# A change to a kernel

A Trainium2 kernel in raw Bass. Each change is traced through the code before it is run; then its result is given, and at the end why.

## The inputs

From the reference program:

~~~python
kernel_name = 'mk_adaln_d1_jaxref_r4_f00bca'
_drawn_inputs = setup_inputs
def setup_inputs(seed: int=0):
    np.random.seed(seed)
    _w = jnp.asarray
    def _L0_attn_setup():
        import jax, jax.numpy as jnp
        import numpy as np
        EPS = 1e-08
        def _combine(c1, c2):
            a1, b1 = c1
            a2, b2 = c2
            return (a1 * a2, a2 * b1 + b2)
        key = jax.random.key(seed)
        ks = jax.random.split(key, 5)
        B, S, D = (4, 512, 256)
        H = 2 * D
        x = jax.random.normal(ks[0], (B, S, D), dtype=jnp.float32)
        rms_scale = jnp.ones((D,), dtype=jnp.float32)
        split_scale = jax.random.uniform(ks[1], (D,), dtype=jnp.float32)
        W_K = jax.random.normal(ks[2], (D, H), dtype=jnp.float32) * D ** (-0.5)
        W_ugg = jax.random.normal(ks[3], (D, 3 * H), dtype=jnp.float32) * D ** (-0.5)
        W_out = jax.random.normal(ks[4], (H, D), dtype=jnp.float32) * H ** (-0.5)
        return {'x': x, 'rms_scale': rms_scale, 'split_scale': split_scale, 'W_K': W_K, 'W_ugg': W_ugg, 'W_out': W_out}
    _L0_attn_in = _L0_attn_setup()
    def _L0_ffn_setup():
        import jax, jax.numpy as jnp
        import numpy as np
        N_EMBED = 256
        FFN_HIDDEN = 1024
        NUM_EXPERTS = 8
        TOP_K = 2
        key = jax.random.key(seed)
        ks = jax.random.split(key, 8)
        d, f, E = (N_EMBED, FFN_HIDDEN, NUM_EXPERTS)
        s_d = 1.0 / np.sqrt(d)
        s_f = 1.0 / np.sqrt(f)
        return {'x': jax.random.normal(ks[0], (2, 512, d), dtype=jnp.float32), 'Wg': jax.random.uniform(ks[1], (d, E), jnp.float32, -s_d, s_d), 'bg': jax.random.uniform(ks[2], (E,), jnp.float32, -s_d, s_d), 'W1': jax.random.uniform(ks[3], (E, d, f), jnp.float32, -s_d, s_d), 'b1': jax.random.uniform(ks[4], (E, f), jnp.float32, -s_d, s_d), 'W2': jax.random.uniform(ks[5], (E, f, d), jnp.float32, -s_f, s_f), 'b2': jax.random.uniform(ks[6], (E, d), jnp.float32, -s_f, s_f)}
    _L0_ffn_in = _L0_ffn_setup()
    _L0_c = _w((lambda *s: np.random.randn(*s).astype(np.float32) * 0.05)(4, 256))
    _L0_wmod = _w((lambda *s: np.random.randn(*s).astype(np.float32) * 0.05)(256, 6 * 256) * 256 ** (-0.5))
    _d = {'L0_attn_x': _L0_attn_in['x'], 'L0_attn_rms_scale': _L0_attn_in['rms_scale'], 'L0_attn_split_scale': _L0_attn_in['split_scale'], 'L0_attn_W_K': _L0_attn_in['W_K'], 'L0_attn_W_ugg': _L0_attn_in['W_ugg'], 'L0_attn_W_out': _L0_attn_in['W_out'], 'L0_ffn_Wg': _L0_ffn_in['Wg'], 'L0_ffn_bg': _L0_ffn_in['bg'], 'L0_ffn_W1': _L0_ffn_in['W1'], 'L0_ffn_b1': _L0_ffn_in['b1'], 'L0_ffn_W2': _L0_ffn_in['W2'], 'L0_ffn_b2': _L0_ffn_in['b2'], 'L0_c': _L0_c, 'L0_wmod': _L0_wmod}
    _x0 = _d['L0_attn_x']
    _d['L0_attn_x'] = jax.random.normal(jax.random.fold_in(jax.random.key(seed), 1), (4, 1024, 256), dtype=_x0.dtype)
    del _x0
    return _d
def setup_inputs(seed=0):
    import zlib
    import numpy as np
    out = dict(_drawn_inputs(seed))
    spreads = {'L0_attn_rms_scale': (1.0, 0.6)}
    factors = {'L0_attn_split_scale': 4.433,
     'L0_attn_W_K': 8.0,
     'L0_ffn_bg': 8.0,
     'L0_ffn_b1': 25.42,
     'L0_ffn_b2': 8.0}
    for name, (base, spread) in spreads.items():
        noise = np.random.default_rng([zlib.crc32(name.encode()), seed]).standard_normal(out[name].shape)
        drawn = base * np.exp(spread * noise) if base else spread * noise
        out[name] = jnp.asarray(drawn.astype(out[name].dtype))
    for name, factor in factors.items():
        out[name] = (out[name] * factor).astype(out[name].dtype)
    return out
~~~

## The kernel

This version passes the check below. Parts that the changes do not touch are left out, as marked.

~~~python
from contextlib import ExitStack
import concourse.bass as bass
from concourse import mybir
F32 = mybir.dt.float32
F32R = mybir.dt.float32r
BF16 = mybir.dt.bfloat16
I32 = mybir.dt.int32
ALU = mybir.AluOpType
ACT = mybir.ActivationFunctionType
AX = mybir.AxisListType.X
D = 256
H = 512
E = 8
# ... lines 14 to 18 left out
DW = D + MW
NG = 8
NB = 4
TOK = NG * T
CAP = TOK
MAGIC = 0x5F3759DF
KINDS = (("k_ready", 0), ("in_gated", 2), ("scanned", 1), ("o_gated", 3))
X_LOADED = ("x_loaded0", "x_loaded1", "x_loaded2")
SEMAPHORES = (
    "x_loaded0", "x_loaded1", "x_loaded2", "wk_loaded", "wugg_loaded", "wout_loaded", "wmod_loaded", "wmod2_loaded",
    "vec_loaded", "gate_loaded", "b2_loaded", "const_made", "iota_made", "vec_turned", "vec_copied", "c_sigmoid",
    "c_silu", "scale_made", "mod_made", "mod0_copied", "mod_copied", "mod_guarded", "mod_written", "mod_loaded0",
    "mod_loaded1", "mod_loaded2", "zero_made", "pads_zeroed", "w_high", "w_low", "wout_gated", "b1_copied",
    "x_stats", "x_scaled", "h_ready", "h_squared", "rms_ready", "xn_ready", "xn_turned", "xn_high", "xn_low",
    "hx_ready", "main_done", "in_gated", "k_ready", "out_gated", "u_gated", "w_ready", "scanned",
    "o_gated", "projected", "x2_ready", "x2_stored0", "x2_stored1",
    "x2_summed", "x2_mean", "x2_squared", "x2_stats", "x2_scaled", "x2_scaled_last", "h2_ready", "h2_ready_last", "h2_turned", "h2t_copied", "logits_done",
    "chosen", "ranked", "ranks_read", "places_ready", "sent0", "sent1", "sent2", "counted", "late_ready",
    "total_counted", "counts_ready", "gate_diff", "gate_sigmoid", "weights_ready", "pad_places", "pads_sent0",
    "pads_sent1", "few_ready", "pads_done", "meta_made", "meta_copied", "gb_loaded", "tick_pool", "tick_sp",
    "raw_loaded0", "raw_loaded1", "split_high1", "split_high2", "split_low1", "split_low2", "rows_loaded",
    "rows_turned", "rows_high", "rows_low", "layer1_done", "gelu_done", "hidden_low", "layer2_done", "y_taken",
    "y_ready", "y_sent0", "y_sent1", "dve_a", "dve_b", "dve_c", "act_own", "pool_own",
)
def build(nc, x, rms, split, W_K, W_ugg, W_out, Wg, bg, W1, b1, W2, b2, c, wmod, out):
# ... lines 44 to 50 left out
    with ExitStack() as ctx:
        def sb(stack, name, shape, dt=F32):
            return stack.enter_context(nc.sbuf_tensor(name, shape, dt))
        h2all = sb(ctx, "h2all", [128, 4 * NG, DW])
# ... lines 55 to 57 left out
        ident = sb(ctx, "ident", [128, 128])
        upper = sb(ctx, "upper", [128, 128], BF16)
        ones = sb(ctx, "ones", [128, 128], BF16)
        zcol = sb(ctx, "zcol", [128, 1])
# ... lines 62 to 69 left out
        iof = sb(ctx, "iof", [128, 210])
# ... lines 71 to 84 left out
        selb = sb(ctx, "selb", [128, 4, E], BF16)
        csum = sb(ctx, "csum", [128, E], BF16)
# ... lines 87 to 93 left out
        nf = sb(ctx, "nf", [128, 2, E])
        few = sb(ctx, "few", [128, 1], I32)
        gl = sb(ctx, "gl", [128, 1])
        lateint = sb(ctx, "lateint", [1, 1], I32)
        ncmp = sb(ctx, "ncmp", [128, 2, E, 14])
# ... lines 99 to 104 stand in the diff
        yb = [ctx.enter_context(nc.psum_tensor(f"yb{i}", [128, 512], F32)) for i in range(2)]
        with ExitStack() as p1:
            WH = sb(p1, "WH", [128, 2, 2048], F32R)
# ... lines 108 to 146 left out
        b2b = x2f.rearrange("p (e d) -> p e d", e=E)
# ... lines 148 to 156 left out
        thr = iof[:, 64:176].rearrange("p (e m) -> p e m", e=E)
# ... lines 158 to 161 left out
        S = {name: ctx.enter_context(nc.semaphore("s_" + name)) for name in SEMAPHORES}
        own = {"dve_a": 0, "dve_b": 0, "dve_c": 0, "act_own": 0, "pool_own": 0}
        def past(e, name, n):
            if n > 0:
                e.wait_ge(S[name], n)
        def bc(ap, j):
            return ap.unsqueeze(1).to_broadcast([128, j, ap.shape[-1]])
        def link(e, ins, name):
            own[name] += 1
            ins.then_inc(S[name], 1)
            e.wait_ge(S[name], own[name])
        def lk(e, ins, name):
            own[name] += 1
            n = own[name]
            ins.then_inc(S[name], 1)
            yield
            e.wait_ge(S[name], n)
        def weave(*chains):
            live = list(chains)
            while live:
                for chain in list(live):
                    if next(chain, "done") == "done":
                        live.remove(chain)
        def mod(b, n):
            return mb[:, b % 3, n * D:(n + 1) * D]
# ... lines 187 to 201 left out
        def split_low(e, n, q):
            r = slice(q * 512, (q + 1) * 512)
            e.wait_ge(S["split_high1" if q < 4 else "split_high2"], 4 * n + q % 4 + 1)
            e.tensor_tensor(SL[n % 2][:, r], wraw[n % 2][:, r], SH[n % 2][:, r].bitcast(F32), ALU.subtract)\
                .then_inc(S["split_low1" if q < 5 else "split_low2"], 1)
        def split_done(e, n):
            e.wait_ge(S["split_low1"], 5 * (n + 1))
            e.wait_ge(S["split_low2"], 3 * (n + 1))
        def counts_of(e):
            rs = [e.alloc_register(f"counts{h}") for h in range(2)]
            for h in range(2):
                e.reg_load(rs[h], kpk[0:1, h:h + 1])
            return rs
# ... lines 215 to 244 left out
        def sp_program(e):
# ... lines 246 to 254 left out
            e.dma_start(vrow[0:64, :], b1.rearrange("e (f p) -> (e f) p", p=128)).then_inc(S["vec_loaded"], 16)
            e.dma_start(vrow[64:66, :], rms.rearrange("(c p) -> c p", p=128)).then_inc(S["vec_loaded"], 16)
            e.dma_start(vrow[66:68, :], split.rearrange("(c p) -> c p", p=128)).then_inc(S["vec_loaded"], 16)
            e.dma_start(vrow[68:76, :], c.rearrange("b (c p) -> (b c) p", p=128)).then_inc(S["vec_loaded"], 16)
# ... lines 259 to 265 left out
            e.dma_start(wg[:, :, :], Wg.rearrange("(c p) n -> p c n", p=128)).then_inc(S["gate_loaded"], 16)
            e.dma_start(bgb[:, :], bg.partition_broadcast(128)).then_inc(S["gate_loaded"], 16)
# ... lines 268 to 272 left out
            e.dma_start(mb[:, 0, 2 * D:6 * D], modd[0, 2 * D:6 * D].partition_broadcast(128))\
                .then_inc(S["mod_loaded0"], 16)
            for b in range(1, 3):
                e.dma_start(mb[:, b, :], modd[b, :].partition_broadcast(128)).then_inc(S[f"mod_loaded{b}"], 16)
# ... lines 277 to 282 left out
            def store_x2(g):
                e.wait_ge(S["x2_ready"], g + 1)
                e.dma_start(rows(out_rows, g), x2b[:, g % 2, :, :]).then_inc(S[f"x2_stored{g % 2}"], 16)
            for g in range(NG):
                if g == 3:
                    e.wait_ge(S["h2_ready"], 2)
                    e.dma_start(mb[:, 0, :], modd[3, :].partition_broadcast(128)).then_inc(S["mod_loaded0"], 16)
                if g + 3 < NG:
                    e.wait_ge(S["hx_ready"], g + 1)
# ... lines 292 to 307 stand in the diff
                due("rows_turned", 2)
                due("meta_copied", 1)
# ... lines 310 to 318 left out
            with e.If_ne(r_late, 0):
                e.wait_ge(S["sent2"], 16 * 8 * 2)
                e.wait_ge(S["counts_ready"], 1)
# ... lines 322 to 324 left out
            for n in range(E):
# ... lines 326 to 333 left out
                    e.reg_add(r_pos, r_pos, 128)
                    return Xd[bass.ds(e.snap(r_at, min_val=0, max_val=E * CAP - 128), 128), :]
# ... lines 336 to 341 stand in the diff
                        split_done(e, n)
                        load_w1(n + 2)
                if n == 0:
# ... lines 345 to 350 stand in the diff
                if n + 2 < E:
                    load_w2(n + 2)
            load(lambda j: Xd[0:128, :])
        def pool_program(e):
            e.memset(ident[:, :], 0.0).then_inc(S["const_made"], 1)
            e.memset(upper[:, :], 1.0).then_inc(S["const_made"], 1)
            e.memset(ones[:, :], 1.0).then_inc(S["const_made"], 1)
            e.memset(zcol[:, :], 0.0).then_inc(S["const_made"], 1)
            e.wait_ge(S["const_made"], 4)
            e.affine_select(out=ident[:, :], in_=ident[:, :], compare_op=ALU.not_equal, fill=1.0, base=0,
                            pattern=[[-1, 128]], channel_multiplier=1).then_inc(S["const_made"], 1)
            e.affine_select(out=upper[:, :], in_=upper[:, :], compare_op=ALU.is_gt, fill=0.0, base=0,
                            pattern=[[1, 128]], channel_multiplier=-1).then_inc(S["const_made"], 1)
            e.memset(csum[:, :], 0.0).then_inc(S["const_made"], 1)
            e.memset(zfill, 0.0).then_inc(S["zero_made"], 1)
            e.iota(ioi[:, 0:32].rearrange("p (j e) -> p j e", j=4), [[0, 4], [1, E]], base=-8,
                   channel_multiplier=0).then_inc(S["iota_made"], 1)
            e.iota(ioi[:, 32:64].rearrange("p (j e) -> p j e", j=4), [[0, 4], [CAP, E]], base=0,
                   channel_multiplier=0).then_inc(S["iota_made"], 1)
            e.iota(ioi[:, 64:176].rearrange("p (e m) -> p e m", e=E), [[0, E], [TE, 14]], base=2 * TE,
                   channel_multiplier=0).then_inc(S["iota_made"], 1)
            e.iota(ioi[:, 176:178], [[128, 2]], base=-127, channel_multiplier=1).then_inc(S["iota_made"], 1)
            e.iota(ioi[:, 180:196].rearrange("p (j e) -> p j e", j=2), [[128, 2], [256, E]], base=E * CAP,
                   channel_multiplier=1).then_inc(S["iota_made"], 1)
            for i in range(E // 2):
                e.memset(p32[:, :, i], float(32 ** i)).then_inc(S["iota_made"], 1)
            e.iota(ioi[:, 178:180], [[128, 2]], base=0, channel_multiplier=0).then_inc(S["iota_made"], 1)
# ... lines 378 to 382 left out
            e.wait_ge(S["vec_copied"], 1)
            e.tensor_tensor(sv[:, :], vT[:, 64:66], vT[:, 66:68], ALU.mult).then_inc(S["scale_made"], 1)
            e.wait_ge(S["c_sigmoid"], 1)
            e.tensor_tensor(scT[:, :, :].rearrange("p c b -> p b c"), vT[:, 68:76].rearrange("p (b c) -> p b c", b=NB),
                            sgc[:, :].rearrange("p (b c) -> p b c", b=NB), ALU.mult).then_inc(S["c_silu"], 1)
            e.wait_ge(S["iota_made"], 6 + E // 2)
            e.tensor_copy(iof[:, 0:196], ioi[:, 0:196]).then_inc(S["iota_made"], 1)
            def token_columns():
                e.wait_ge(S["mod_made"], 5)
                e.wait_ge(S["pads_zeroed"], 16 * E)
                e.memset(h2all[:, :, D + 6:D + 8], 0.0).then_inc(S["meta_made"], 1)
# ... lines 394 to 397 left out
            def ln1_modulate(g):
# ... lines 399 to 406 left out
                e.tensor_tensor(hg, hg, bc(mod(b, 0), 4), ALU.add).then_inc(S["h_ready"], 1)
# ... lines 408 to 421 left out
            def ln2_modulate(g):
                b = g // 2
                e.wait_ge(S["x2_scaled"], g + 1)
                hv = h2all[:, 4 * g:4 * g + 4, 0:D]
                link(e, e.tensor_tensor(hv, hv, bc(mod(b, 4), 4), ALU.mult), "pool_own")
                e.tensor_tensor(hv, hv, bc(mod(b, 3), 4), ALU.add).then_inc(S["h2_ready"], 1)
            def send(g, half):
# ... lines 429 to 433 left out
                for j in range(4 * g + 2 * half, 4 * g + 2 * half + 2):
                    for p in (pos[:, 0, :], pos[:, 1, :]):
                        e.indirect_dma_start(out=Xd, out_offset=bass.IndirectOffsetOnAxis(ap=p[:, j:j + 1], axis=0),
                                             in_=h2all[:, j, :], in_offset=None).then_inc(S[name], 16)
            for g in range(NG):
# ... lines 439 to 455 left out
                    pads_put(e, 0)
                if g >= 2:
# ... lines 458 to 465 stand in the diff
            send(g, 1)
            rl, due = counter(e, "pool", ("y_ready", "meta_copied", "y_sent0", "y_sent1", "gb_loaded"))
            e.wait_ge(S["counts_ready"], 2)
            ks = counts_of(e)
# ... lines 470 to 479 left out
            e.wait_ge(S["x2_stored0"], 16 * (NG // 2))
            e.wait_ge(S["x2_stored1"], 16 * (NG // 2))
# ... lines 482 to 484 left out
            e.wait_ge(S["few_ready"], 1)
            r_few = e.alloc_register("pool_few")
            e.reg_load(r_few, few[0:1, 0:1])
# ... lines 488 to 492 left out
            for n in range(E):
                def tile(first, parts):
                    if first and n + 1 < E:
# ... lines 496 to 515 left out
        def act_program(e):
# ... lines 517 to 538 left out
            def ln1_xn(g):
                e.wait_ge(S["rms_ready"], g + 1)
                past(e, "xn_turned", 2 * g)
# ... lines 542 to 544 left out
            def xn_high(g):
                for k in range(2):
                    e.wait_ge(S["xn_turned"], 2 * g + k + 1)
                    past(e, "main_done", 16 * (g - 1))
                    e.activation(xh[:, g % 2, k, :], tp[k][:, :], ACT.Copy).then_inc(S["xn_high"], 1)
            def gates_in(g, hc):
                n = 4 * g + hc
                past(e, "scanned", n - 3)
                past(e, "k_ready", n - 3)
                link(e, e.activation(kb[:, hc, 0:1], kb[:, hc, T:T + 1] if g % 2 else zcol[:, :], ACT.Copy), "act_own")
# ... lines 555 to 557 left out
                past(e, "u_gated", n - 1)
# ... lines 559 to 563 left out
            def ln2_square(g):
                e.wait_ge(S["x2_mean"], g + 1)
                e.wait_ge(S["x2_ready"], g + 1)
                past(e, "x2_squared", g)
                for j in range(4):
                    i = e.activation(sqk[:, j, :], x2b[:, g % 2, j, :], ACT.Square, bias=sm2[:, 1, j:j + 1],
                                     accum_out=sm2[:, 2, j:j + 1])
                i.then_inc(S["x2_squared"], 1)
# ... lines 572 to 578 stand in the diff
            def h2t_copy(g):
                past(e, "logits_done", g)
                for k in range(2):
                    e.wait_ge(S["h2_turned"], 2 * g + k + 1)
                    e.activation(h2T[:, k, :], tp[k][:, :], ACT.Copy).then_inc(S["h2t_copied"], 1)
            def gate_sigmoid(g):
                e.wait_ge(S["gate_diff"], g + 1)
                past(e, "weights_ready", g)
                e.activation(sgw[:, :, :], exw[:, :, :], ACT.Sigmoid).then_inc(S["gate_sigmoid"], 1)
            e.wait_ge(S["const_made"], 4)
            e.activation(gl[:, :], zcol[:, :], ACT.Sigmoid)
            e.wait_ge(S["vec_turned"], 1)
            e.activation(vT[:, :], tp[0][:, 0:76], ACT.Copy).then_inc(S["vec_copied"], 1)
            e.wait_ge(S["vec_copied"], 1)
            e.activation(sgc[:, :], vT[:, 68:76], ACT.Sigmoid).then_inc(S["c_sigmoid"], 1)
# ... lines 594 to 604 left out
            for g in range(NG):
# ... lines 606 to 628 left out
                else:
                    ln2_scale(g - 1)
# ... lines 631 to 636 left out
            g = NG - 1
            h2t_copy(g - 1)
# ... lines 639 to 647 stand in the diff
                    due("rows_turned", 1)
                    e.activation(fh[:, k, :], tp[k][:, 0:TE], ACT.Copy).then_inc(S["rows_high"], 1)
# ... lines 650 to 658 stand in the diff
                    c_ = slice(0, 128 * parts)
                    for f in range(NF):
# ... lines 661 to 664 left out
                        e.activation(h32[:, f % 2, c_], mm[f % 4][:, c_], ACT.Gelu_apprx_tanh, bias=bias)
                        e.activation(hh[:, f, c_], mm[f % 4][:, c_], ACT.Gelu_apprx_tanh, bias=bias)\
                            .then_inc(S["gelu_done"], 1)
# ... lines 668 to 673 stand in the diff
                n = 4 * g + hc
                e.wait_ge(S["xn_low"], 2 * g + 2)
# ... lines 676 to 679 left out
                for q in range(2 * part, 2 * part + 2):
                    emptied, kind = KINDS[q]
                    past(e, emptied, n)
# ... lines 683 to 691 left out
            def turn_xn(g):
                e.wait_ge(S["xn_ready"], g + 1)
                e.wait_ge(S["vec_copied"], 1)
                past(e, "xn_low", 2 * g)
                past(e, "ranks_read", g - 2)
                for k in range(2):
                    for j in range(4):
                        i = e.transpose(tp[k][:, j * 128:(j + 1) * 128], xnb[:, j, k * 128:(k + 1) * 128], ident[:, :])
                    i.then_inc(S["xn_turned"], 1)
            def project(g, hc):
# ... lines 702 to 704 left out
                if hc == 0:
                    past(e, "x2_ready", g)
                for j in range(4):
                    i = e.matmul(yb[j // 2][:, (j % 2) * D:(j % 2 + 1) * D], og[:, n % 2, j * 128:(j + 1) * 128],
                                 wog[:, (g // 2) % 2, hc, :], start=(hc == 0 and j % 2 == 0), stop=(hc == 3),
                                 skip_group_check=True)
# ... lines 711 to 721 stand in the diff
            def logits(g):
                e.wait_ge(S["h2t_copied"], 2 * g + 2)
                e.wait_ge(S["gate_loaded"], 32)
# ... lines 725 to 732 left out
                i.then_inc(S["logits_done"], 1)
            def rank(g):
                e.wait_ge(S["chosen"], g + 1)
                past(e, "counted", g)
                e.wait_ge(S["const_made"], 7)
                flat = selb[:, :, :].rearrange("p j e -> p (j e)")
                if g >= NG - 2:
                    e.wait_ge(S["in_gated"], 4 * NG)
                    e.wait_ge(S["ranks_read"], g)
                o = at_places(g)
                e.matmul(o, upper[:, :], flat, start=True, stop=False, skip_group_check=True)
                for q in range(1, 4):
                    e.matmul(o[:, E * q:4 * E], ones[:, :], flat[:, 0:E * (4 - q)], start=False, stop=False,
                             skip_group_check=True)
                e.matmul(o, ones[:, :], bc(csum[:, :], 4), start=False, stop=True,
                         skip_group_check=True).then_inc(S["ranked"], 1)
            e.wait_ge(S["const_made"], 6)
            e.wait_ge(S["vec_loaded"], 64)
            e.transpose(tp[0][:, 0:76], vrow[:, :], ident[0:76, 0:76]).then_inc(S["vec_turned"], 1)
# ... lines 752 to 766 left out
            for g in range(NG):
# ... lines 768 to 778 left out
                if g >= 2:
                    rank(g - 2)
# ... lines 781 to 787 left out
                    turn_h2(g - 1)
                project(g, 2)
# ... lines 790 to 801 stand in the diff
                for k in range(2):
                    for j in range(2):
                        i = e.transpose(tp[k][:, j * 128:(j + 1) * 128], xin[:, j, k * 128:(k + 1) * 128], ident[:, :])
# ... lines 805 to 808 left out
            ks = []
            for n in range(E):
# ... lines 811 to 817 stand in the diff
                        for t, (a, b) in enumerate(((w1h, fh), (w1h, fl), (w1l, fh))):
                            i = e.matmul(mm[f % 4][:, 0:TE], a[:, k, f * 128:(f + 1) * 128], b[:, k, :],
                                         start=(k == 0 and t == 0), stop=(k == 1 and t == 2))
                    i.then_inc(S["layer1_done"], 1)
                def layer2(f, parts):
# ... lines 823 to 825 left out
                    for j in range(parts):
                        for t, (a, b) in enumerate(((hh, w2h), (hh, w2l), (hl, w2h))):
                            i = e.matmul(yb[0][:, j * D:(j + 1) * D], a[:, f, j * 128:(j + 1) * 128], b[:, f, :],
                                         start=(f == 0 and j == 0 and t == 0), stop=(f == NF - 1 and t == 2),
                                         skip_group_check=True)
                    i.then_inc(S["layer2_done"], 1)
                def tile(first, parts):
# ... lines 833 to 838 stand in the diff
                    if first and n == 0:
                        e.wait_ge(S["counts_ready"], 2)
                        ks.extend(counts_of(e))
# ... lines 842 to 844 left out
                tiles(e, ks, n, tile)
        def dve_program(e):
            def rsqrt(v, y, a):
                yield from lk(e, e.tensor_scalar(a.bitcast(I32), v.bitcast(I32), 1, None, ALU.logical_shift_right), "dve_a")
                yield from lk(e, e.tensor_scalar(y.bitcast(I32), a.bitcast(I32), -1, MAGIC, ALU.mult, ALU.add), "dve_a")
                for _ in range(3):
                    yield from lk(e, e.tensor_tensor(a, y, y, ALU.mult), "dve_a")
                    yield from lk(e, e.scalar_tensor_tensor(a, a, -0.5, v, ALU.mult, ALU.mult), "dve_a")
                    yield from lk(e, e.scalar_tensor_tensor(y, a, 1.5, y, ALU.add, ALU.mult), "dve_a")
            def moments(src, q, y, free, free_n, ready):
                for j in range(4):
                    i = e.bn_stats(bst[:, q, j, :], src[:, j, :])
                yield from lk(e, i, "dve_a")
                for j in range(4):
                    i = e.bn_aggr(mv[:, q, j, :], bst[:, q, j, :])
                yield from lk(e, i, "dve_a")
                v, a = nt[:, 2 * q, :], nt[:, 2 * q + 1, :]
                yield from lk(e, e.tensor_scalar(v, mv[:, q, :, 1], 1e-5, None, ALU.add), "dve_a")
                past(e, free, free_n)
# ... lines 864 to 872 left out
                yield from lk(e, e.tensor_scalar(v, ss[:, g % 2, :], 1.0 / D, 1e-34, ALU.mult, ALU.max), "dve_a")
                yield from rsqrt(v, y, a)
                yield from lk(e, e.tensor_tensor(d, v, y, ALU.mult), "dve_a")
                yield from lk(e, e.tensor_scalar(d, d, 1e-8, None, ALU.add), "dve_a")
# ... lines 877 to 918 left out
                    link(e, e.tensor_copy(cy[:, hc:hc + 1], ob[:, T - 1:T]), "dve_a")
            def add_y(g):
# ... lines 921 to 925 left out
                if g < NG - 1:
# ... lines 927 to 931 left out
                    i.then_inc(S["x2_ready"], 1)
                    e.wait_ge(S["x2_ready"], g + 1)
# ... lines 934 to 938 left out
                i.then_inc(S["x2_ready"], 1)
            def ln2_stats(g):
                e.wait_ge(S["x2_ready"], g + 1)
                if g < NG - 1:
                    y = rsn2[:, g % 2, :, :]
                    v, a = nt[:, 2, :], nt[:, 3, :]
                    e.wait_ge(S["x2_squared"], g + 1)
                    yield from lk(e, e.tensor_scalar(v, sm2[:, 2, :], 1.0 / D, 1e-5, ALU.mult, ALU.add), "dve_a")
                    past(e, "x2_scaled", g - 1)
                    yield from rsqrt(v, y[:, 0, :], a)
                    e.tensor_tensor(y[:, 1, :], sm2[:, 1, :], y[:, 0, :], ALU.mult).then_inc(S["x2_stats"], 1)
                    return
                yield from moments(x2b[:, g % 2, :, :], 1, rsn2[:, g % 2, :, :], "x2_scaled", g - 1, "x2_stats")
            def top2(g):
                e.wait_ge(S["logits_done"], g + 1)
                m1, m2 = mx1[:, :], mx2[:, :]
                sel1, sel2 = (sel[:, q, :, :] for q in range(2))
                def wide(v):
                    return v.unsqueeze(2).to_broadcast([128, 4, E])
                def first(src, mx, to):
                    yield from lk(e, e.tensor_tensor(rt[:, 0, :, :], src, wide(mx), ALU.is_equal), "dve_b")
                    yield from lk(e, e.tensor_tensor(rt[:, 0, :, :], rt[:, 0, :, :], em8, ALU.mult), "dve_b")
                    yield from lk(e, e.tensor_reduce(rmin[:, :], rt[:, 0, :, :], AX, ALU.min), "dve_b")
                    yield from lk(e, e.tensor_tensor(to, em8, wide(rmin[:, :]), ALU.is_equal), "dve_b")
                yield from lk(e, e.tensor_tensor(Lg[:, :, :], at_logits(g).rearrange("p (j e) -> p j e", j=4),
                                                 bc(bgb[:, :], 4), ALU.add), "dve_b")
                yield from lk(e, e.tensor_reduce(m1, Lg[:, :, :], AX, ALU.max), "dve_b")
                yield from first(Lg[:, :, :], m1, sel1)
                yield from lk(e, e.scalar_tensor_tensor(rt[:, 1, :, :], sel1, -3e38, Lg[:, :, :], ALU.mult, ALU.add), "dve_b")
                yield from lk(e, e.tensor_reduce(m2, rt[:, 1, :, :], AX, ALU.max), "dve_b")
                yield from first(rt[:, 1, :, :], m2, sel2)
                e.tensor_tensor(selb[:, :, :], sel1, sel2, ALU.add).then_inc(S["chosen"], 1)
                yield
                past(e, "weights_ready", g)
                e.tensor_tensor(exw[:, :, 0:E], Lg[:, :, :], wide(m1), ALU.subtract)
                yield
                e.tensor_tensor(exw[:, :, E], m2, m1, ALU.subtract).then_inc(S["gate_diff"], 1)
            def gate_weights(g):
                hm = h2all[:, 4 * g:4 * g + 4, :]
                e.wait_ge(S["gate_sigmoid"], g + 1)
                yield from lk(e, e.tensor_scalar(exw[:, :, :], sgw[:, :, :], -1.0, 1.0, ALU.mult, ALU.add), "dve_c")
                yield from lk(e, e.reciprocal(exw[:, :, :], exw[:, :, :]), "dve_c")
                yield from lk(e, e.tensor_tensor(exw[:, :, :], sgw[:, :, :], exw[:, :, :], ALU.mult), "dve_c")
                yield from lk(e, e.tensor_reduce(wsum[:, 0, :], exw[:, :, 0:E], AX, ALU.add), "dve_c")
                yield from lk(e, e.scalar_tensor_tensor(wsum[:, 1, :], wsum[:, 0, :], 1e-8, exw[:, :, E],
                                                        ALU.mult, ALU.add), "dve_c")
                yield from lk(e, e.tensor_scalar(wsum[:, 1, :], wsum[:, 1, :], 1.0, None, ALU.add), "dve_c")
                yield from lk(e, e.reciprocal(hm[:, :, D], wsum[:, 1, :]), "dve_c")
                e.tensor_tensor(hm[:, :, D + 1], exw[:, :, E], hm[:, :, D], ALU.mult).then_inc(S["weights_ready"], 1)
            def place(g):
                e.wait_ge(S["ranked"], g + 1)
                sel1, sel2 = (sel[:, q, :, :] for q in range(2))
                e.tensor_tensor(rt[:, 2, :, :], at_places(g).rearrange("p (j e) -> p j e", j=4), ebase, ALU.add)\
                    .then_inc(S["ranks_read"], 1)
                yield
                e.wait_ge(S["ranks_read"], g + 1)
                if g == NG - 2:
                    e.tensor_scalar(lateint[0:1, 0:1], rt[0:1, 2, 0, 0:1], float(TE), None, ALU.is_lt)\
                        .then_inc(S["late_ready"], 1)
                    yield
                yield from lk(e, e.tensor_tensor(rt[:, 3, :, :], rt[:, 2, :, :], sel1, ALU.mult), "dve_b")
                hm = h2all[:, 4 * g:4 * g + 4, :]
                e.wait_ge(S["meta_made"], 7)
                yield from lk(e, e.tensor_reduce(hm[:, :, D + 2], rt[:, 3, :, :], AX, ALU.add), "dve_b")
                yield from lk(e, e.tensor_tensor(rt[:, 3, :, :], rt[:, 2, :, :], sel2, ALU.mult), "dve_b")
# ... lines 1004 to 1009 stand in the diff
            def pads_go(n0, n1):
                t, x_, v = (prex[:, q, :, n0:n1] for q in range(1, 4))
                dmp = dump[:, :, n0:n1]
                link(e, e.tensor_tensor(t, x_, dmp, ALU.subtract), "dve_a")
                link(e, e.tensor_tensor(t, t, v, ALU.mult), "dve_a")
                link(e, e.tensor_tensor(t, t, dmp, ALU.add), "dve_a")
                e.tensor_scalar(prei[:, :, n0:n1], t, float(DW // MW), float(D // MW), ALU.mult, ALU.add)\
                    .then_inc(S["pad_places"], 1)
            def pads():
                x_, v = prex[:, 2, :, :], prex[:, 3, :, :]
                link(e, e.tensor_tensor(x_, rt[:, 2, 0:2, :], tq.unsqueeze(2).to_broadcast([128, 2, E]), ALU.subtract),
                     "dve_a")
                link(e, e.tensor_tensor(v, x_, ebase[:, 0:2, :], ALU.is_ge), "dve_a")
                link(e, e.scalar_tensor_tensor(v, selb[:, 0:2, :], 0.5, v, ALU.is_lt, ALU.mult), "dve_a")
                pads_go(0, 1)
            def pads_where():
                a, x_, v = (prex[:, q, :, :] for q in (0, 2, 3))
                link(e, e.tensor_tensor(a, ebase[:, 0:2, :], bc(nf[:, 0, :], 2), ALU.add), "dve_a")
                link(e, e.tensor_tensor(a, x_, a, ALU.is_ge), "dve_a")
                link(e, e.tensor_tensor(v, v, a, ALU.mult), "dve_a")
# ... lines 1030 to 1047 stand in the diff
            e.wait_ge(S["mod_made"], 2)
            e.tensor_copy(mb[:, 0, 0:D], yb[0][:, 0:D]).then_inc(S["mod0_copied"], 1)
            e.wait_ge(S["mod0_copied"], 2)
            e.wait_ge(S["x_scaled"], 1)
            link(e, e.tensor_tensor(hb[:, 0, :, :], hb[:, 0, :, :], bc(mod(0, 1), 4), ALU.mult), "dve_a")
            e.tensor_tensor(hb[:, 0, :, :], hb[:, 0, :, :], bc(mod(0, 0), 4), ALU.add).then_inc(S["h_ready"], 1)
            weights_low(0, 0)
            weights_low(0, 1)
            weave(ln1_norm(0))
# ... lines 1057 to 1059 left out
            for g in range(NG):
                if g == 0:
                    mod_guards()
                    weave(ln1_stats(1))
                elif g + 2 < NG:
                    weave(ln1_stats(g + 2), ln1_norm(g + 1))
                elif g + 1 < NG:
                    weave(ln1_norm(g + 1))
# ... lines 1068 to 1070 left out
                if g >= 2:
                    weave(top2(g - 2))
                recur(g, 1)
                if g == 0:
                    weave(ln1_norm(1), ln1_stats(2))
                weave(*([ln2_stats(g - 1)] if g >= 1 else []), *([place(g - 2), gate_weights(g - 2)] if g >= 2 else []))
                if g == 2:
                    pads()
                recur(g, 2)
                if g + 1 < NG:
                    xn_low(g + 1)
# ... lines 1082 to 1106 stand in the diff
            e.reg_mov(rl["dve_c"], own["dve_c"])
            def mark(ins):
                ins.then_inc(S["dve_c"], 1)
            def part():
                for k in range(2):
                    due("rows_high", 1)
                    e.tensor_tensor(fl[:, k, :], tp[k][:, 0:TE], fh[:, k, :].bitcast(F32), ALU.subtract)\
# ... lines 1114 to 1117 left out
            e.sem_inc(S["hidden_low"], 2)
            e.sem_inc(S["y_taken"], 1)
            e.reg_mov(rl["y_taken"], 1)
# ... lines 1121 to 1129 stand in the diff
                    small = {
                        1: lambda: e.tensor_tensor(a, at, nom[:, :].unsqueeze(2).to_broadcast([128, 2, 2]), ALU.is_ge),
                        2: lambda: e.scalar_tensor_tensor(b, at, float((n + 1) * CAP), a, ALU.is_lt, ALU.mult),
                        3: lambda: e.tensor_tensor(c_, b, xm[:, :, 0:2], ALU.mult),
                        4: lambda: e.tensor_reduce(wB[:, :], c_, AX, ALU.add),
# ... lines 1135 to 1137 left out
                    if first:
                        mark(e.tensor_scalar(nom[:, :], nom0, float(n * CAP), None, ALU.add))
                        due("dve_c", 1)
                    for f in range(NF):
# ... lines 1142 to 1149 left out
                        if first and n == 0 and f == 4:
                            ks.extend(counts_of(e))
                        if first and n == 0 and f == NF - 1:
                            pads_where()
                        if first and n + 1 < E:
                            if f < 4:
                                split_high(e, n + 1, f)
                            if f in (2, 3, 5, 6):
                                split_low(e, n + 1, (2, 3, 5, 6).index(f))
                    if first and n + 1 < E:
# ... lines 1160 to 1165 left out
                    e.tensor_tensor(ytmp[:, 0:parts, :], yb[0][:, 0:parts * D].rearrange("p (j d) -> p j d", j=parts),
                                    bc(b2b[:, n, :], parts), ALU.add).then_inc(S["y_taken"], 1)
# ... lines 1168 to 1210 left out
~~~

## The check

Each version is built for the chip and then run in the instruction-level simulator with its race detector on. The run must end, and the outputs must be finite and agree with the reference within bounds. A version can fail by a data race, a semaphore race, a deadlock, NaN or inf, wrong values, a read of memory that it has not written, or a refusal by the build. The simulator fills memory that was never written with NaN and refuses most reads of bytes that still belong to an earlier tile. The race detector takes semaphore waits and drains, with what follows from them, as order. Queue order serves between TensorE's matmuls and transposes, except in the row-tile case below; on another engine it does not order a compute instruction's write after an earlier compute instruction's read, whatever the distance. It also counts as data races, when nothing orders them, two engines on one PSUM bank and 32-partition quadrant, reads included; two matmuls from different row tiles of one tiling mode into one bank and quadrant; and two Pool instructions in which different Q7 cores both read or both write the same 16 partitions, the cores being counted from each operand's start partition. A wait on an engine's compute instruction covers its earlier compute instructions. Most reads of SBUF or PSUM bytes last written under another tensor's name are refused, padding included.

## Change 1, to the kernel above

~~~diff
--- before.py
+++ after.py
@@ -99,6 +99,7 @@
         kf2 = sb(ctx, "kf2", [128, 2, E])
         kpk = sb(ctx, "kpk", [128, 2], I32)
         kf = sb(ctx, "kf", [128, E])
+        kf3 = sb(ctx, "kf3", [128, 4])
         nmint = sb(ctx, "nmint", [128, E], I32)
         tp = [ctx.enter_context(nc.psum_tensor(f"tp{i}", [128, 512], F32)) for i in range(2)]
         mm = [ctx.enter_context(nc.psum_tensor(f"mm{i}", [128, 512], F32)) for i in range(4)]
@@ -292,16 +293,13 @@
                     e.dma_start(xb[:, g % 3, :, :], rows(x_rows, g + 3)).then_inc(S[X_LOADED[g % 3]], 16)
                 if g >= 1:
                     store_x2(g - 1)
-            store_x2(NG - 1)
             e.wait_ge(S["sent0"], 16 * 8 * 4)
             load_w1(1)
             load_w2(1)
-            e.wait_ge(S["x2_scaled"], NG - 1)
-            e.wait_ge(S["x2_scaled_last"], 1)
-            e.wait_ge(S["x2_stored0"], 16 * (NG // 2))
-            e.wait_ge(S["x2_stored1"], 16 * (NG // 2))
-            e.dma_start(b2b[:, :, :].rearrange("p e d -> p (e d)"),
-                        b2.rearrange("e d -> (e d)").partition_broadcast(128)).then_inc(S["b2_loaded"], 16)
+            store_x2(NG - 1)
+            def load_b2(n0, n1):
+                e.dma_start(b2b[:, n0:n1, :].rearrange("p e d -> p (e d)"),
+                            b2[n0:n1, :].rearrange("e d -> (e d)").partition_broadcast(128)).then_inc(S["b2_loaded"], 16)
             r_pos, r_at, r_last = (e.alloc_register("sp_" + k) for k in ("pos", "at", "last"))
             rl, due = counter(e, "sp", ("rows_turned", "meta_copied"))
             def load(rows_of):
@@ -336,6 +334,11 @@
                 def tile(first, parts):
                     load(rows_of)
                     if first and n == 0:
+                        e.wait_ge(S["x2_scaled"], NG)
+                        e.wait_ge(S["x2_scaled_last"], 1)
+                        e.wait_ge(S["x2_stored0"], 16 * (NG // 2))
+                        e.wait_ge(S["x2_stored1"], 16 * (NG // 2))
+                        load_b2(0, 1)
                         e.wait_ge(S["counts_ready"], 2)
                         e.reg_load(r_last, nmint[0:1, n:n + 1])
                     if first and n + 2 < E:
@@ -345,6 +348,7 @@
                     tile(True, 2)
                     ks = counts_of(e)
                     e.wait_ge(S["sent2"], 16 * 8 * 2)
+                    load_b2(1, E)
                     more_tiles(e, ks, n, tile)
                 else:
                     tiles(e, ks, n, tile)
@@ -458,8 +462,6 @@
                     send(g - 2, 0)
             g = NG - 1
             send(g - 2, 1)
-            for q in range(5, 8):
-                split_low(e, 0, q)
             send(g - 1, 0)
             send(g - 1, 1)
             send(g, 0)
@@ -572,7 +574,7 @@
             def ln2_scale(g):
                 e.wait_ge(S["x2_stats"], g + 1)
                 e.wait_ge(S["pads_zeroed"], 16 * E)
-                for j in range(4):
+                for j in range(4) if g < NG - 1 else range(2, 4):
                     scale, bias = (rsn2[:, g % 2, q, j:j + 1] for q in range(2))
                     i = e.activation(h2all[:, 4 * g + j, 0:D], x2b[:, g % 2, j, :], ACT.Identity, scale=scale, bias=bias)
                 i.then_inc(S["x2_scaled"], 1)
@@ -639,9 +641,9 @@
             for q in range(8):
                 split_high(e, 0, q)
             gate_sigmoid(g - 1)
+            ln2_scale(g)
             h2t_copy(g)
             gate_sigmoid(g)
-            e.activation(gl[:, :], zcol[:, :], ACT.Gelu_apprx_tanh)
             rl, due = counter(e, "act", ("layer1_done", "hidden_low", "layer2_done", "rows_turned"))
             def part():
                 for k in range(2):
@@ -650,9 +652,10 @@
             e.reg_mov(rl["rows_turned"], 2)
             e.sem_inc(S["gelu_done"], 4)
             part()
-            e.wait_ge(S["counts_ready"], 2)
+            e.activation(gl[:, :], zcol[:, :], ACT.Gelu_apprx_tanh)
+            e.wait_ge(S["logits_done"], NG)
             e.activation(b1T[:, :], vT[:, 0:64], ACT.Copy).then_inc(S["b1_copied"], 1)
-            ks = counts_of(e)
+            ks = []
             e.wait_ge(S["b1_copied"], 1)
             for n in range(E):
                 def tile(first, parts):
@@ -668,6 +671,9 @@
                         if first and n + 1 < E and f >= 4:
                             split_high(e, n + 1, f)
                     part()
+                    if first and n == 0:
+                        e.wait_ge(S["counts_ready"], 2)
+                        ks.extend(counts_of(e))
                 tiles(e, ks, n, tile)
         def pe_program(e):
             def main_part(g, hc, part):
@@ -711,11 +717,17 @@
                 i.then_inc(S["projected"], 1)
             def turn_h2(g):
                 e.wait_ge(S["h2_ready"], min(g + 1, NG - 1))
-                past(e, "h2_ready_last", g - NG + 2)
                 e.wait_ge(S["xn_low"], 2 * min(g + 3, NG))
                 past(e, "ranks_read", min(g, NG - 2))
+                if g == NG - 1:
+                    e.wait_ge(S["h2_ready_last"], 1)
+                    for k in range(2):
+                        for j in range(2):
+                            e.transpose(tp[k][:, j * 128:(j + 1) * 128],
+                                        h2all[:, 4 * g + j, k * 128:(k + 1) * 128], ident[:, :])
+                    e.wait_ge(S["h2_ready_last"], 2)
                 for k in range(2):
-                    for j in range(4):
+                    for j in range(2 if g == NG - 1 else 0, 4):
                         i = e.transpose(tp[k][:, j * 128:(j + 1) * 128],
                                         h2all[:, 4 * g + j, k * 128:(k + 1) * 128], ident[:, :])
                     i.then_inc(S["h2_turned"], 1)
@@ -790,12 +802,14 @@
             g = NG - 1
             project(g, 3)
             logits(g - 1)
+            rank(g - 1)
             turn_h2(g)
-            rank(g - 1)
             logits(g)
             rank(g)
-            e.wait_ge(S["counted"], NG)
-            e.matmul(yb[1][:, 0:E], ones[:, :], csum[:, :], start=True, stop=True).then_inc(S["total_counted"], 1)
+            e.wait_ge(S["x2_ready"], NG)
+            for j in range(4):
+                e.matmul(yb[1][:, 0:E], ones[:, :], selb[:, j, :], start=(j == 0), stop=False)
+            e.matmul(yb[1][:, 0:E], ones[:, :], csum[:, :], start=False, stop=True).then_inc(S["total_counted"], 1)
             rl, due = counter(e, "pe", ("gelu_done", "hidden_low", "y_taken", "rows_loaded", "rows_low"))
             def turn():
                 due("rows_loaded", 32)
@@ -811,7 +825,11 @@
                 s = n % 2
                 w1h, w1l = (t[s][:, 0:2048].rearrange("p (c n) -> p c n", c=2) for t in (SH, SL))
                 w2h, w2l = (t[s][:, 2048:4096].rearrange("p (c n) -> p c n", c=NF) for t in (SH, SL))
-                split_done(e, n)
+                if n == 0:
+                    e.wait_ge(S["split_low1"], 5)
+                    e.wait_ge(S["ranks_read"], NG)
+                else:
+                    split_done(e, n)
                 def layer1(f, parts):
                     due("gelu_done", 1)
                     for k in range(2):
@@ -833,6 +851,8 @@
                     due("rows_low", 2)
                     for f in range(NF):
                         layer1(f, parts)
+                        if first and n == 0 and f == 4:
+                            e.wait_ge(S["split_low2"], 3)
                         if f >= 4:
                             layer2(f - 4, parts)
                     layer2(NF - 4, parts)
@@ -1004,6 +1024,8 @@
                 yield from lk(e, e.tensor_reduce(hm[:, :, D + 3], rt[:, 3, :, :], AX, ALU.add), "dve_b")
                 e.tensor_copy(pos[:, :, 4 * g:4 * g + 4], hm[:, :, D + 2:D + 4].rearrange("p j q -> p q j"))\
                     .then_inc(S["places_ready"], 1)
+                if g == NG - 1:
+                    return
                 past(e, "counted", g)
                 yield from lk(e, e.tensor_reduce(kf[:, :], selb[:, :, :].rearrange("p j e -> p e j"), AX, ALU.add), "dve_b")
                 e.tensor_tensor(csum[:, :], csum[:, :], kf[:, :], ALU.add).then_inc(S["counted"], 1)
@@ -1030,18 +1052,19 @@
                 pads_go(1, E)
             def counts():
                 e.wait_ge(S["total_counted"], 1)
-                link(e, e.tensor_copy(nf[:, 0, :], yb[1][:, 0:E]), "dve_a")
-                link(e, e.tensor_scalar(nf[:, 1, :], nf[:, 0, :], -128.0, None, ALU.add), "dve_a")
+                yield from lk(e, e.tensor_copy(nf[:, 0, :], yb[1][:, 0:E]), "dve_a")
+                yield from lk(e, e.tensor_scalar(nf[:, 1, :], nf[:, 0, :], -128.0, None, ALU.add), "dve_a")
                 e.tensor_scalar(nmint[:, :], nf[:, 1, :], 0.0, None, ALU.max).then_inc(S["counts_ready"], 1)
-                link(e, e.tensor_tensor(ncmp[:, :, :, :], nf[:, :, :].unsqueeze(3).to_broadcast([128, 2, E, 14]),
-                                        thr.unsqueeze(1).to_broadcast([128, 2, E, 14]), ALU.is_gt), "dve_a")
-                link(e, e.tensor_reduce(kf2[:, :, :], ncmp[:, :, :, :], AX, ALU.add), "dve_a")
-                link(e, e.scalar_tensor_tensor(kf2[:, 0, :], kf2[:, 0, :], 2.0, kf2[:, 1, :], ALU.add, ALU.add), "dve_a")
-                link(e, e.tensor_tensor(kf2[:, 0, :], kf2[:, 0, :], iof[:, 196:204], ALU.mult), "dve_a")
-                link(e, e.tensor_reduce(kf[:, 0:2], kf2[:, 0, :].rearrange("p (h i) -> p h i", h=2), AX, ALU.add), "dve_a")
-                e.tensor_copy(kpk[:, :], kf[:, 0:2]).then_inc(S["counts_ready"], 1)
-                link(e, e.tensor_reduce(kf[:, 2:3], nf[:, 1, :], AX, ALU.min), "dve_a")
-                e.tensor_scalar(few[:, :], kf[:, 2:3], 0.0, None, ALU.is_lt).then_inc(S["few_ready"], 1)
+                yield from lk(e, e.tensor_tensor(ncmp[:, :, :, :], nf[:, :, :].unsqueeze(3).to_broadcast([128, 2, E, 14]),
+                                                 thr.unsqueeze(1).to_broadcast([128, 2, E, 14]), ALU.is_gt), "dve_a")
+                yield from lk(e, e.tensor_reduce(kf2[:, :, :], ncmp[:, :, :, :], AX, ALU.add), "dve_a")
+                yield from lk(e, e.scalar_tensor_tensor(kf2[:, 0, :], kf2[:, 0, :], 2.0, kf2[:, 1, :], ALU.add, ALU.add), "dve_a")
+                yield from lk(e, e.tensor_tensor(kf2[:, 0, :], kf2[:, 0, :], iof[:, 196:204], ALU.mult), "dve_a")
+                yield from lk(e, e.tensor_reduce(kf3[:, 0:2], kf2[:, 0, :].rearrange("p (h i) -> p h i", h=2), AX, ALU.add), "dve_a")
+                e.tensor_copy(kpk[:, :], kf3[:, 0:2]).then_inc(S["counts_ready"], 1)
+                yield
+                yield from lk(e, e.tensor_reduce(kf3[:, 2:3], nf[:, 1, :], AX, ALU.min), "dve_a")
+                e.tensor_scalar(few[:, :], kf3[:, 2:3], 0.0, None, ALU.is_lt).then_inc(S["few_ready"], 1)
             weave(ln1_stats(0))
             e.wait_ge(S["mod_made"], 1)
             e.tensor_scalar(mb[:, 0, D:2 * D], mm[3][:, 0:D], 1.0, None, ALU.add).then_inc(S["mod0_copied"], 1)
@@ -1082,25 +1105,24 @@
                 recur(g, 3)
             g = NG - 1
             add_y(g)
-            weave(ln2_stats(g))
+            weave(ln2_stats(g), top2(g - 1))
             e.wait_ge(S["x2_stats"], NG)
-            for j in range(4):
+            for j in range(2):
                 i = e.tensor_scalar(h2all[:, 4 * g + j, 0:D], x2b[:, g % 2, j, :], rsn2[:, g % 2, 0, j:j + 1],
                                     rsn2[:, g % 2, 1, j:j + 1], ALU.mult, ALU.add)
             i.then_inc(S["x2_scaled_last"], 1)
             e.wait_ge(S["x2_scaled_last"], 1)
-            hv = h2all[:, 4 * g:4 * g + 4, 0:D]
-            link(e, e.tensor_tensor(hv, hv, bc(mod(g // 2, 4), 4), ALU.mult), "dve_a")
-            e.tensor_tensor(hv, hv, bc(mod(g // 2, 3), 4), ALU.add).then_inc(S["h2_ready_last"], 1)
-            weave(top2(g - 1))
+            for j in range(0, 4, 2):
+                if j:
+                    e.wait_ge(S["x2_scaled"], NG)
+                hv = h2all[:, 4 * g + j:4 * g + j + 2, 0:D]
+                link(e, e.tensor_tensor(hv, hv, bc(mod(g // 2, 4), 2), ALU.mult), "dve_a")
+                e.tensor_tensor(hv, hv, bc(mod(g // 2, 3), 2), ALU.add).then_inc(S["h2_ready_last"], 1)
             weave(place(g - 1), gate_weights(g - 1))
-            for q in range(0, 2):
+            for q in range(5):
                 split_low(e, 0, q)
             weave(top2(g))
-            weave(place(g), gate_weights(g))
-            for q in range(2, 5):
-                split_low(e, 0, q)
-            counts()
+            weave(place(g), gate_weights(g), counts())
             rl, due = counter(e, "dve", ("gelu_done", "rows_high", "layer2_done", "y_taken", "y_sent0", "y_sent1", "rows_loaded", "gb_loaded", "dve_c"))
             e.reg_mov(rl["gelu_done"], 4)
             e.reg_mov(rl["layer2_done"], NF)
@@ -1121,9 +1143,11 @@
             ks = []
             part()
             columns()
+            for q in range(5, 8):
+                split_low(e, 0, q)
             for n in range(E):
-                if n == 0:
-                    e.wait_ge(S["b2_loaded"], 16)
+                if n < 2:
+                    e.wait_ge(S["b2_loaded"], 16 * (n + 1))
                 def tile(first, parts):
                     a, b, c_ = (wsl[:, q, :, :] for q in range(3))
                     at = xm[:, :, 2:4]
~~~

### Trace

1. Hunks in order.
 - New SBUF `kf3` [128,4].
 - SP: `store_x2(NG-1)` moves after the weight loads. `load_b2` becomes two DMAs on `b2_loaded`: `load_b2(0, 1)` in the first tile, and `load_b2(1, E)` after that tile and `sent2`.
 - Pool: `split_low(e, 0, 5..7)` goes away.
 - ACT: `ln2_scale(7)` now does j 2,3. The Gelu warm-up moves, `b1T` waits `logits_done`, and `counts_of` moves into the tile.
 - PE: `turn_h2(7)` runs in halves and `rank(6)` comes before it. The total is summed from `selb` and `csum` in `yb[1]`, and `split_done` is split for n=0.
 - DVE: `place(7)` returns early, `counts` becomes a generator using `kf3`, and the last group's scaling goes by halves. `split_low` is reordered, and `b2_loaded` is waited at 16 and 32.

2. `kf3`: 16 bytes of data per partition. Columns 0:2 are written by a linked reduce before the copy to `kpk`, and column 2 by a linked reduce before `few`. Column 3 is never read. This closes.

3. Do the moved stores hang? `store_x2(7)` waits `x2_ready` 8, and DVE's `add_y(7)` raises it without any SP event after `sent0`. The `x2_stored` waits in tile 0 come after the store is issued. No cycle.

4. Is b2 written over live `x2b`? `b2b = x2f.rearrange(...)`, and the old waits on `x2_scaled` show that it covers the x2 buffers. The first piece waits `x2_scaled` 8 (7 groups plus the new ACT half of group 7), `x2_scaled_last` 1 and both store totals of 64. DVE's bn_stats precede `x2_stats`, hence the scaling. The second piece follows on the same sequencer after those waits. The bytes are safe.

5. Who meets DVE's waits on `b2_loaded`? The increments are 16 from `load_b2(0, 1)` and 16 from `load_b2(1, E)`. DVE waits 16 at n=0 and 32 at n=1. The 32 is the whole total and sound. The 16 is sound only if the second DMA cannot add to the semaphore until the first has landed or DVE has passed the wait.

6. SP's path between the two DMAs, by hand:
 - `load_b2(0, 1)`;
 - `wait_ge(S["counts_ready"], 2)`, met by DVE's `counts()`, well before DVE's b2 wait;
 - `reg_load(r_last, ...)`;
 - `split_done(e, 0)`, needing `split_low1` 5 and `split_low2` 3;
 - `load_w1(2)`, whose body is left out;
 - `counts_of`, which only loads registers;
 - `wait_ge(S["sent2"], 256)`;
 - `load_b2(1, E)`.

 The last of `split_low2` comes from DVE's `split_low(e, 0, 7)`, placed before `for n in range(E)` and so before `wait_ge(S["b2_loaded"], 16)`. `sent2` belongs to Pool's sends, which need DVE's places and weights and nothing after DVE's b2 wait. No printed line makes SP wait on `b2_loaded` or on anything DVE does after that wait.

7. Could one queue supply the order? Both DMAs are issued from SP. The Trainium skill's DMA page says that completion is not FIFO per issuing engine, and that with two DMAs in flight on one semaphore a wait can be filled by the later one's early engine completions. So 16 can be reached by a mix, with part of `b2b[:, 0, :]` not landed.

8. Contrast with the printed code: `mod_loaded0` also carries two DMAs, but its second is issued only after `wait_ge(S["h2_ready"], 2)`, downstream of its users. `vec_loaded` is waited only at its full 64 and `gate_loaded` at its full 32. The x stores alternate over `x2_stored0` and `x2_stored1`. Here nothing comparable separates the two increments. This is a semaphore race, with a possible stale read of expert 0's bias behind it.

9. `split_low2`: can Pool's n=1 share fill PE's wait for 3? Pool's later lines are left out. `split_low(1, 5)` would need `split_high2` 6, which takes ACT's f=5. That needs `layer1(5)`, issued after PE's `wait_ge(S["split_low2"], 3)` at f=4. For q ≥ 5 the order holds.

10. Last-group scaling: DVE writes h2all j 0,1 and ACT writes j 2,3. DVE's second half waits `x2_scaled` 8. PE's first transposes wait `h2_ready_last` 1 and the rest wait 2. Before `ln2_scale(7)` ACT needs `gate_diff` 7, which `top2(6)` gives in the weave before DVE's wait. `rank(6)` needs `chosen` 7 from that same `top2`, so its new place before `turn_h2` makes no cycle.

11. The total: `rank(7)` has waited `chosen` 8 and `counted` 7, so `selb` and `csum` are final, and `place(7)` no longer adds. The four `selb` matmuls plus `csum` give all 32 tiles. `start` is true only at j=0. `x2_ready` 8 replaces `counted` 8 as the guard on `add_y`'s reads of `yb`. The bf16 counts are small integers and exact.

12. The weave of `place(7)`, `gate_weights(7)` and `counts()`: the links use `dve_b`, `dve_c` and `dve_a`, so the counts do not mix. PE reaches `total_counted` after `rank(7)`, which needs `top2(7)` and `place(6)`, both before this weave. No hang.

13. PE at n=0: `ranks_read` 8 covers the place reads in PSUM. The last three quarters of W2's low half (q 5 to 7) are waited at f=4, before `layer2(0)`. ACT's `ks` is filled inside tile 0, as DVE already does. What `b1T` overlays is not printed, so the `logits_done` guard is left undecided.

14. Forecast: steps 6 and 7 give a fault on every schedule as far as order goes, since `load_b2(1, E)` is unordered with DVE's wait for 16. No earlier hang, refusal or certain data race was found. The remaining doubt is whether the unseen `load_w1` body orders the two, or whether the detector lets one SP queue order both increments. The expected first failure is a semaphore race on `b2_loaded`.

Verdict before the run: it fails with a semaphore race (chance of passing: 17 in 100).

### Result

The version failed with a semaphore race.

~~~text
SemaphoreRace: SP (I-172) increments semaphore 110:s_b2_loaded from 16 to 32 and is not ordered after DVE (I-11679)'s wait for it >= 16, which can be met by SP (I-163) (incremented it to 16) and also by this update: on hardware the wait may pass after either.
~~~

## Trying a fix

Steps 5 to 7 found it. SP I-163 is `load_b2(0, 1)` and I-172 is `load_b2(1, E)`, which takes `b2_loaded` from 16 to 32. DVE I-11679 is the n=0 wait for 16. A second semaphore for the later piece separates them without delaying SP.

~~~diff
--- before.py
+++ after.py
@@ -39,5 +39,5 @@
     "raw_loaded0", "raw_loaded1", "split_high1", "split_high2", "split_low1", "split_low2", "rows_loaded",
     "rows_turned", "rows_high", "rows_low", "layer1_done", "gelu_done", "hidden_low", "layer2_done", "y_taken",
-    "y_ready", "y_sent0", "y_sent1", "dve_a", "dve_b", "dve_c", "act_own", "pool_own",
+    "y_ready", "y_sent0", "y_sent1", "dve_a", "dve_b", "dve_c", "act_own", "pool_own", "b2_loaded1",
 )
 def build(nc, x, rms, split, W_K, W_ugg, W_out, Wg, bg, W1, b1, W2, b2, c, wmod, out):
@@ -300,5 +300,6 @@
             def load_b2(n0, n1):
                 e.dma_start(b2b[:, n0:n1, :].rearrange("p e d -> p (e d)"),
-                            b2[n0:n1, :].rearrange("e d -> (e d)").partition_broadcast(128)).then_inc(S["b2_loaded"], 16)
+                            b2[n0:n1, :].rearrange("e d -> (e d)").partition_broadcast(128))\
+                    .then_inc(S["b2_loaded1" if n0 else "b2_loaded"], 16)
             r_pos, r_at, r_last = (e.alloc_register("sp_" + k) for k in ("pos", "at", "last"))
             rl, due = counter(e, "sp", ("rows_turned", "meta_copied"))
@@ -1148,5 +1149,5 @@
             for n in range(E):
                 if n < 2:
-                    e.wait_ge(S["b2_loaded"], 16 * (n + 1))
+                    e.wait_ge(S["b2_loaded1" if n else "b2_loaded"], 16)
                 def tile(first, parts):
                     a, b, c_ = (wsl[:, q, :, :] for q in range(3))
~~~

Each semaphore now receives one increment of 16, and DVE waits for that whole total, so neither wait can be met by the other piece. The pieces write disjoint columns of `b2b`, and expert 0 reads only the first. The names grow from 112 to 113, which fits unless left-out code takes many. The main risk is a second fault hidden behind this one, such as in the `b1T` overlay. Chance of passing: 85 in 100.

The patched version passed the check.

The run confirms the cause and that 113 names build; the patched version was not run on a chip. The patch cures the fault: `b2_loaded` and `b2_loaded1` each get one DMA's 16 and are each waited at that full total, and both pieces may still be in flight together. It adds no wait and gives up no part of the change. The feared second fault, such as in the `b1T` overlay, did not show.

## Why change 1 failed

The rule is that a wait that is to show by a count that DMAs have landed is safe only if each further increment is ordered after that wait or after the increments it counted. It is the check's rule, and the Trainium skill's DMA page gives its ground: each DMA's 16 arrives as separate engine completions. Before the change a single DMA fed the single wait. A chip is exposed too: DVE could add partly landed `b2b[:, 0, :]` into expert 0's output.

The trace in hindsight. Steps 5 to 7 decided it. Step 8's contrast with `mod_loaded0` holds in the printed lines, where the second load follows `wait_ge(S["h2_ready"], 2)`.

Step 6 rested partly on `load_w1`, whose body is left out; the result settles that doubt, since the message calls the second increment not ordered after the wait. Step 13 left what `b1T` overlays undecided, and step 9 noted Pool's unseen lines. The patched version keeps those parts of the change, so the check has no objection to them there; that says nothing about a chip.

To carry over. When one DMA is split into pieces that are waited for separately on a shared semaphore, check that each later piece is issued only after the earlier piece has landed or its wait has passed, or that each piece has its own semaphore; issue from the same queue does not order their completions.
